# A change to a kernel

A Trainium2 kernel in Tile for eight cores. Each change is traced through the code before it is run; then its result is given, and at the end why.

## The reference

~~~python
import numpy as np
import jax
import jax.numpy as jnp
def _softmax(x, axis=-1):
    return jax.nn.softmax(x, axis=axis)
def _gelu(x):
    return jax.nn.gelu(x, approximate=True)
def _silu(x):
    return jax.nn.silu(x)
def _sigmoid(x):
    return jax.nn.sigmoid(x)
def _layernorm(x, axis=-1, eps=1e-05):
    m = jnp.mean(x, axis=axis, keepdims=True)
    v = jnp.var(x, axis=axis, keepdims=True)
    return (x - m) / jnp.sqrt(v + eps)
def _scatter_add(tgt, idx, src, axis=0):
    return tgt.at[idx].add(src)
def _segment_sum(src, seg, n):
    return jax.ops.segment_sum(src, seg, n)
kernel_name = 'mk_rec_standalone_d1_rec_r8_cd14e1'
def setup_float32(seed: int=0):
    np.random.seed(seed)
    _w = jnp.asarray
    def _rec_inputs():
        import jax
        import jax.numpy as jnp
        _rk = jax.random.key(0)
        r_F = -7.10856e-05 + 0.999911 * jax.random.normal(jax.random.fold_in(_rk, 1), (2048, 64, 128), jnp.float32)
        return r_F
    r_F = _rec_inputs()
    def _L0_rec_setup():
        import jax, jax.numpy as jnp
        import numpy as np
        B, NF, D = (1024, 64, 128)
        key = jax.random.key(0)
        k1, k2, k3, k4 = jax.random.split(key, 4)
        F = jax.random.normal(k1, (B, NF, D), dtype=jnp.float32)
        W = jax.random.normal(k2, (NF, NF, D), dtype=jnp.float32) * 0.05
        K_w = jax.random.normal(k3, (D, D), dtype=jnp.float32) * (1.0 / np.sqrt(D))
        Q_w = jax.random.normal(k4, (D, D), dtype=jnp.float32) * (1.0 / np.sqrt(D))
        return {'F': F, 'W': W, 'K_w': K_w, 'Q_w': Q_w}
    _L0_rec_all = _L0_rec_setup()
    _L0_rec_in = {k: v for k, v in _L0_rec_all.items() if k in ('W', 'K_w', 'Q_w')}
    del _L0_rec_all
    return {'r_F': r_F, 'L0_rec_W': _L0_rec_in['W'], 'L0_rec_K_w': _L0_rec_in['K_w'], 'L0_rec_Q_w': _L0_rec_in['Q_w']}
def reference_float32(r_F, L0_rec_W, L0_rec_K_w, L0_rec_Q_w):
    import jax
    import jax.numpy as jnp
    def _L0_rec_ref(F, W, K_w, Q_w):
        import jax, jax.numpy as jnp
        import numpy as np
        B, NF, D = (1024, 64, 128)
        Kf = jnp.einsum('bjd,ed->bje', F, K_w)
        S = jnp.einsum('bid,bjd->bij', F, Kf)
        out = jnp.einsum('bij,ijd->bid', S, W)
        out = out + jnp.einsum('bid,ed->bie', F, Q_w)
        return out
    y = _L0_rec_ref(r_F, L0_rec_W, L0_rec_K_w, L0_rec_Q_w)
    return y
_drawn_inputs = setup_float32
def setup_float32(seed=0):
    import zlib
    import numpy as np
    out = dict(_drawn_inputs(seed))
    spreads = {}
    factors = {}
    for name, (base, spread) in spreads.items():
        noise = np.random.default_rng([zlib.crc32(name.encode()), seed]).standard_normal(out[name].shape)
        drawn = base * np.exp(spread * noise) if base else spread * noise
        out[name] = jnp.asarray(drawn.astype(out[name].dtype))
    for name, factor in factors.items():
        out[name] = (out[name] * factor).astype(out[name].dtype)
    return out
def setup_inputs():
    return {k: jnp.asarray(v).astype(jnp.bfloat16) for k, v in setup_float32(0).items()}
def reference(**inputs):
    out = reference_float32(**{k: v.astype(jnp.float32) for k, v in inputs.items()})
    return jax.tree.map(lambda v: v.astype(jnp.bfloat16), out)
~~~

## The kernel

This version passes the check below.

~~~python
import contextlib
import numpy as np
from concourse import mybir
import concourse.bass as bass
from concourse.kernels.custom_comms.operand import get_peer_info
from concourse.libnrt import PhysicalAddress
from concourse.replica_groups import logical_to_physical_core_id
from concourse.masks import make_identity
BF = mybir.dt.bfloat16
F32 = mybir.dt.float32
NF, D = 64, 128
ROUNDS = [16] + [32] * 8
NE = 5
EARLY = sum(ROUNDS[:NE])
LATE = sum(ROUNDS[NE:])
RB = 3
def input_shard_spec():
    return {}
def diag(ap, step, n):
    l = [list(x) for x in ap.ap]
    return bass.AP(ap.tensor, ap.offset, l[:2] + [[step, n]] + l[2:])
def rank_pa(arm, rank):
    logical = arm.logical - arm.logical % 8 + rank
    phys = logical_to_physical_core_id(logical, arm.node_id_4)
    return PhysicalAddress.from_phys(phys, node_id=arm.node_id_4)
def kernel(tc, ins, outs):
    nc = tc.nc
    F, W, Kw, Qw = ins["r_F"], ins["L0_rec_W"], ins["L0_rec_K_w"], ins["L0_rec_Q_w"]
    out = outs[0]
    starts = np.cumsum([0] + ROUNDS)[:-1].tolist()
    NR = len(ROUNDS)
    with contextlib.ExitStack() as es:
        E = es.enter_context
        const = E(tc.sbuf_pool(name="const", bufs=1))
        fpool = E(tc.sbuf_pool(name="fpool", bufs=1))
        work = E(tc.sbuf_pool(name="work", bufs=2))
        loads = E(tc.sbuf_pool(name="loads", bufs=4))
        rpool = E(tc.sbuf_pool(name="rpool", bufs=1))
        psum = E(tc.psum_pool(name="psum", bufs=1))
        osb = [fpool.tile([128, nb // 2, D], BF, name=f"o{r}") for r, nb in enumerate(ROUNDS)]
        fts = {}
        def batch0(rank, r):
            if r < NE:
                return rank * EARLY + starts[r]
            return 8 * EARLY - LATE + rank * LATE + starts[r] - EARLY
        recv = [rpool.tile([128, 7, 16, D], BF, name=f"recv{k}") for k in range(RB)]
        wt = const.tile([128, 32, D], BF, name="wt")
        ksb = const.tile([128, D], BF, name="ksb")
        qsb = const.tile([128, D], BF, name="qsb")
        qT = const.tile([128, D], BF, name="qT")
        ident = const.tile([128, 128], BF, name="ident")
        warm = const.tile([128, 512], BF, name="warm")
        scr = const.tile([128, 8], BF, name="scr")
        def rows(x, b0, nb):
            if nb == 32:
                return x[b0:b0 + nb].rearrange("b (h t) d -> (b h) t d", t=16)
            return [x[b0:b0 + nb, k * 32:k * 32 + 32].rearrange("b (h t) d -> b h (t d)", t=4) for k in range(2)]
        def halves(buf):
            return [buf[:, k * 4:k * 4 + 4].rearrange("p t d -> p (t d)") for k in range(2)]
        fts[0] = fpool.tile([128, 8, D], BF, name="f0")
        fts[1] = loads.tile([128, 16, D], BF, name="f", tag="f")
        pid = nc.scalar.partition_id()
        lsem = {r: tc.alloc_semaphore(f"ld{r}") for r in range(2, NR)}
        def load_f(r):
            fts[r] = loads.tile([128, 16, D], BF, name="f", tag="f")
            n = ROUNDS[r]
            with tc.tile_critical(name=f"load{r}", done={(lsem[r], 16): [fts[r]]}):
                if r < NE:
                    nc.scalar.dma_start(out=fts[r][:], in_=rows(F[bass.ds(pid * EARLY + starts[r], n)], 0, n)
                                        ).then_inc(lsem[r], 16)
                else:
                    nc.scalar.dma_start(
                        out=fts[r][:], in_=rows(F[bass.ds(pid * LATE + batch0(0, r), n)], 0, n),
                        cond=(pid != 0), cond_hint=True).then_inc(lsem[r], 16)
        es.enter_context(tc.manual_schedule())
        def load_w(k, h, eng):
            i0 = k * 32 + h * 16
            eng.dma_start(out=wt[h * 64:h * 64 + 64, k * 16:k * 16 + 16],
                          in_=W[i0:i0 + 16].rearrange("i j d -> j i d"))
        NC = NR - RB
        cc = E(tc.collective(replica_groups=[list(range(8))], shared_outs=[x[:] for x in recv],
                             sems=NR + NC + 1, alternate_barrier_sems=True))
        make_identity(nc, ident[:])
        nc.vector.memset(warm[:], 0.0)
        nc.scalar.copy(scr[:], warm[:, 0:8])
        for arm in tc.SwitchCoreId([mybir.EngineType.SP], n=128):
            me = arm.logical % 8
            for k in range(2):
                nc.sync.dma_start(out=halves(fts[0])[k], in_=rows(F, batch0(me, 0), 16)[k])
            nc.sync.dma_start(out=ksb[:], in_=Kw[:, :])
            load_w(0, 0, nc.sync)
            load_w(0, 1, nc.sync)
            nc.sync.dma_start(out=qsb[:], in_=Qw[:, :])
            load_w(1, 0, nc.sync)
            load_w(1, 1, nc.sync)
            nc.sync.dma_start(out=fts[1][:], in_=rows(F, batch0(me, 1), 32))
        st = {16: [], 32: []}
        for nb, k in ((16, 0), (32, 0), (32, 1)):
            st[nb].append(const.tile([128, 32, 128], BF, name=f"st{nb}_{k}"))
        nc.vector.memset(st[16][0][:].bitcast(F32), 0.0)
        nc.gpsimd.memset(st[32][0][:].bitcast(F32), 0.0)
        nc.gpsimd.memset(st[32][1][:].bitcast(F32), 0.0)
        def evac(e, o, i):
            if e == 0:
                nc.vector.tensor_copy(o, i)
            else:
                nc.scalar.copy(o, i)
        pw = psum.tile([128, 512], F32, name="pw", tag="o1")
        def filler(n):
            for _ in range(n):
                nc.tensor.matmul(pw[:, 0:128], warm[:, 0:128], warm[:, 0:128], start=True, stop=True)
        filler(18)
        ctx = {}
        use = {nb: 0 for nb in st}
        def begin(r):
            nb = ROUNDS[r]
            c = dict(nb=nb, T=nb // 2, nih=128 // nb, A=64 // nb, g={})
            c["ft"] = work.tile([128, nb, 64], BF, name="ft", tag="ft")
            c["ftc"] = c["ft"][:].rearrange("d b i -> d (b i)")
            if nb == 32:
                v = c["ft"][:].rearrange("d b (h t) -> d (b h) t", t=16)
                c["cols"] = [v[:, :, t] for t in range(16)]
                c["grp"] = [v[:, :, k * 4:k * 4 + 4].rearrange("d p t -> d t p") for k in range(4)]
            else:
                v = c["ft"][:].rearrange("d b (k h t) -> d k b h t", k=2, t=4)
                c["grp"] = [v[:, k].rearrange("d b h t -> d t b h") for k in range(2)]
                c["fq"] = work.tile([128, 8, 128], BF, name="fq", tag="fq")
                c["cols"] = [c["fq"][:, t, :] for t in range(8)]
            c["S"] = st[nb][use[nb] % len(st[nb])]
            use[nb] += 1
            ctx[r] = c
        def TR(r, k):
            c = ctx[r]
            p = psum.tile([128, 4, 128], BF, name="pft", tag=f"ft{k % 2}")
            for t in range(4):
                nc.tensor.transpose(p[:, t, :], fts[r][:, k * 4 + t, :], ident[:])
            if c["nb"] == 32:
                evac(k % 2, c["grp"][k], p[:])
            else:
                evac(k % 2, c["grp"][k], p[:].rearrange("d t (b h) -> d t b h", h=8))
                nc.gpsimd.tensor_copy(c["fq"][:, k * 4:k * 4 + 4].rearrange("d t (b h) -> d t b h", h=8), c["grp"][k])
        def G(r, ch):
            c = ctx[r]
            pg = psum.tile([128, 512], F32, name="pg", tag=f"g{ch % 2}")
            nc.tensor.matmul(pg[:], ksb[:], c["ftc"][:, ch * 512:(ch + 1) * 512], start=True, stop=True)
            c["g"][ch] = work.tile([128, 512], BF, name="g", tag=f"g{ch % 2}")
            evac(ch % 2, c["g"][ch][:], pg[:])
        def SS(r, ch):
            c = ctx[r]
            A, e, g = c["A"], ch % 2, c["g"][ch]
            ps = psum.tile([128, 4, 128], F32, name="ps", tag=f"s{e}")
            for q in range(4):
                b = ch * 512 + q * 128
                nc.tensor.matmul(ps[:, q, :], c["ftc"][:, b:b + 128], g[:, q * 128:q * 128 + 128],
                                 start=(q == 0), stop=(q == 3))
            S = c["S"]
            for k in range(2):
                for bp in range(2):
                    for ihp in range(2):
                        hs = slice(ihp * 64, ihp * 64 + 64)
                        c0 = bp * 64 + k * 32 + ihp * 16
                        src = ps[bp * 64:bp * 64 + 64, :, c0:c0 + 16]
                        b0 = ch * 8 + bp
                        if A == 2:
                            dst = S[hs, k * 16:k * 16 + 16].rearrange("p u (b h) -> p h b u", h=4)[:, k * 2 + ihp, b0:ch * 8 + 8:2]
                            evac(e, dst, src)
                        else:
                            src = src.rearrange("p q (a t) -> p q a t", t=4)
                            base = S[hs, k * 16:k * 16 + 4].rearrange("p t (b h) -> p h b t", h=8)[:, ihp * 4, b0:ch * 8 + 8:2]
                            dst = diag(base, 4 * 128 + 1, 4)
                            evac(e, dst, src)
        def O(r, k):
            c = ctx[r]
            A, T = c["A"], c["T"]
            po = psum.tile([128, 4, 128], F32, name="po", tag=f"o{k % 2}")
            if c["nb"] == 32:
                ws = lambda t: [k * 4 + t, 16 + k * 4 + t]
            else:
                ws = lambda t: [k * 16 + a * 4 + t for a in range(4)]
            for t in range(4):
                for n, i in enumerate(ws(t)):
                    nc.tensor.matmul(po[:, t, :], c["S"][:, i, :], wt[:, i, :], start=(t == 0 and n == 0), stop=False)
            for t in range(4):
                nc.tensor.matmul(po[:, t, :], c["cols"][k * 4 + t], qT[:], start=False, stop=(t == 3))
            evac(k % 2, osb[r][:, k * 4:k * 4 + 4, :], po[:])
        def seq_tr(r):
            return [lambda k=k: TR(r, k) for k in range(ROUNDS[r] // 8)]
        def seq_gs(r):
            C = ROUNDS[r] // 8
            l = [lambda: G(r, 0)]
            for ch in range(1, C):
                l.append(lambda ch=ch: G(r, ch))
                l.append(lambda ch=ch: SS(r, ch - 1))
            l.append(lambda: SS(r, C - 1))
            return l
        begin(0)
        TR(0, 0)
        TR(0, 1)
        filler(5)
        G(0, 0)
        G(0, 1)
        pq = psum.tile([128, 128], BF, name="pq", tag="ft0")
        nc.tensor.transpose(pq[:], qsb[:], ident[:])
        filler(4)
        SS(0, 0)
        SS(0, 1)
        filler(4)
        nc.vector.tensor_copy(qT[:], pq[:])
        load_f(2)
        for r in range(NR):
            K = ROUNDS[r] // 8
            os_ = [lambda k=k: O(r, k) for k in range(K)]
            nxt = []
            if r + 1 < NR:
                begin(r + 1)
                nxt = seq_tr(r + 1) + seq_gs(r + 1)
            if r == 0:
                seq = os_ + nxt
            else:
                seq, n = [], len(nxt)
                for k in range(K):
                    seq.append(os_[k])
                    seq += nxt[k * n // K:(k + 1) * n // K]
            for j, x in enumerate(seq):
                x()
            if r + 3 < NR:
                load_f(r + 3)
        def store(rank, r, buf):
            nb = ROUNDS[r]
            dst = rows(out, batch0(rank, r), nb)
            if nb == 32:
                SP.dma_start(out=dst, in_=buf)
            else:
                for k in range(2):
                    SP.dma_start(out=dst[k], in_=halves(buf)[k])
        SP = nc.sync
        rs, cs, done = cc.sems[:NR], cc.sems[NR:NR + NC], cc.sems[-1]
        for arm in tc.SwitchCoreId([mybir.EngineType.Pool, mybir.EngineType.SP], n=128):
            me = arm.logical % 8
            if me == 0:
                infos = [(rank_pa(arm, q), get_peer_info(arm.pa, rank_pa(arm, q)).peer_dma_mask)
                         for q in range(1, 8)]
                tot = sum(bin(get_peer_info(pa, arm.pa).peer_dma_mask).count("1") for pa, _ in infos)
                cc.wait_entry_barrier(synchronizes=[x[:] for x in recv])
                def arrive(r):
                    cc.wait_inc(rs[r], tot, acquire=[recv[r % RB][:]])
                for r in range(RB):
                    arrive(r)
                for r in range(NR):
                    T = ROUNDS[r] // 2
                    buf = recv[r % RB]
                    if r < NE:
                        store(0, r, osb[r][:])
                    for q in range(1, 8):
                        store(q, r, buf[:, q - 1, 0:T])
                    if r < NC:
                        for pa, m in infos:
                            cc.remote_sem_update(cs[r], pid=pa.pnc, routing_id=pa.rid,
                                                 dma_engine_mask=m & -m, release=[buf[:]], local_sem=done)
                        arrive(r + RB)
                cc.wait_inc(done, 7 * NC, block_collective=True)
            else:
                dst = rank_pa(arm, 0)
                m = get_peer_info(arm.pa, dst).peer_dma_mask
                for r in range(NR):
                    T = ROUNDS[r] // 2
                    if r >= RB:
                        cc.wait_inc(cs[r - RB], 1, block_collective=True)
                    cc.remote_dma(recv[r % RB][:, me - 1, 0:T], osb[r][:], remote_sem=rs[r], pid=dst.pnc,
                                  routing_id=dst.rid, dma_engine_mask=m)
~~~

## The check

Each version is built for the chip and then run in the instruction-level simulator with its race detector on. The run must end, and the outputs must be finite and agree with the reference within bounds. A version can fail by a data race, a semaphore race, a deadlock, NaN or inf, wrong values, a read of memory that it has not written, or a refusal by the build. The simulator fills memory that was never written with NaN and refuses most reads of bytes that still belong to an earlier tile. Tile gives a tile its slot at its first write; tiles of one tag take their slots in the order in which the code first writes them, while other ready work may be reordered; a deadlock over slots is found when the kernel is built.

## Change 1, to the kernel above

~~~diff
--- before.py
+++ after.py
@@ -8,14 +8,20 @@
 from concourse.masks import make_identity
 BF = mybir.dt.bfloat16
 F32 = mybir.dt.float32
+ET = mybir.EngineType
 NF, D = 64, 128
-ROUNDS = [16] + [32] * 8
-NE = 5
+ROUNDS = [16, 16, 16] + [32] * 7
+NE = 6
+NR = len(ROUNDS)
+STARTS = np.cumsum([0] + ROUNDS)[:-1].tolist()
 EARLY = sum(ROUNDS[:NE])
 LATE = sum(ROUNDS[NE:])
 RB = 3
+FBUFS = 3
 def input_shard_spec():
     return {}
+def widx(x):
+    return ((x >> 2) & 1) * 16 + (x >> 3) * 4 + (x & 3)
 def diag(ap, step, n):
     l = [list(x) for x in ap.ap]
     return bass.AP(ap.tensor, ap.offset, l[:2] + [[step, n]] + l[2:])
@@ -23,83 +29,81 @@
     logical = arm.logical - arm.logical % 8 + rank
     phys = logical_to_physical_core_id(logical, arm.node_id_4)
     return PhysicalAddress.from_phys(phys, node_id=arm.node_id_4)
+def batch0(rank, r):
+    if r < NE:
+        return rank * EARLY + STARTS[r]
+    return 8 * EARLY - LATE + rank * LATE + STARTS[r] - EARLY
+def rows(x, b0, nb):
+    return x[b0:b0 + nb].rearrange("b (h t) d -> (b h) t d", t=nb // 2)
 def kernel(tc, ins, outs):
     nc = tc.nc
     F, W, Kw, Qw = ins["r_F"], ins["L0_rec_W"], ins["L0_rec_K_w"], ins["L0_rec_Q_w"]
     out = outs[0]
-    starts = np.cumsum([0] + ROUNDS)[:-1].tolist()
-    NR = len(ROUNDS)
     with contextlib.ExitStack() as es:
         E = es.enter_context
         const = E(tc.sbuf_pool(name="const", bufs=1))
-        fpool = E(tc.sbuf_pool(name="fpool", bufs=1))
-        work = E(tc.sbuf_pool(name="work", bufs=2))
-        loads = E(tc.sbuf_pool(name="loads", bufs=4))
+        opool = E(tc.sbuf_pool(name="opool", bufs=1))
+        work = E(tc.sbuf_pool(name="work", bufs=1))
+        loads = E(tc.sbuf_pool(name="loads", bufs=1))
         rpool = E(tc.sbuf_pool(name="rpool", bufs=1))
         psum = E(tc.psum_pool(name="psum", bufs=1))
-        osb = [fpool.tile([128, nb // 2, D], BF, name=f"o{r}") for r, nb in enumerate(ROUNDS)]
-        fts = {}
-        def batch0(rank, r):
-            if r < NE:
-                return rank * EARLY + starts[r]
-            return 8 * EARLY - LATE + rank * LATE + starts[r] - EARLY
+        osb = [opool.tile([128, nb // 2, D], BF, name=f"o{r}") for r, nb in enumerate(ROUNDS)]
         recv = [rpool.tile([128, 7, 16, D], BF, name=f"recv{k}") for k in range(RB)]
         wt = const.tile([128, 32, D], BF, name="wt")
+        wsh = const.tile([128, 4, D], BF, name="wsh")
         ksb = const.tile([128, D], BF, name="ksb")
         qsb = const.tile([128, D], BF, name="qsb")
         qT = const.tile([128, D], BF, name="qT")
         ident = const.tile([128, 128], BF, name="ident")
         warm = const.tile([128, 512], BF, name="warm")
         scr = const.tile([128, 8], BF, name="scr")
-        def rows(x, b0, nb):
-            if nb == 32:
-                return x[b0:b0 + nb].rearrange("b (h t) d -> (b h) t d", t=16)
-            return [x[b0:b0 + nb, k * 32:k * 32 + 32].rearrange("b (h t) d -> b h (t d)", t=4) for k in range(2)]
-        def halves(buf):
-            return [buf[:, k * 4:k * 4 + 4].rearrange("p t d -> p (t d)") for k in range(2)]
-        fts[0] = fpool.tile([128, 8, D], BF, name="f0")
-        fts[1] = loads.tile([128, 16, D], BF, name="f", tag="f")
+        fts = {}
+        def f_tile(r):
+            T = ROUNDS[r] // 2
+            bufs = 3 if T == 8 else FBUFS
+            fts[r] = loads.tile([128, T, D], BF, name=f"f{T}", tag=f"f{T}", bufs=bufs)
+        n_first = sum(1 for nb in ROUNDS[:NE] if nb == 16) + FBUFS
+        n_first = min(n_first, NE)
+        for r in range(n_first):
+            f_tile(r)
         pid = nc.scalar.partition_id()
-        lsem = {r: tc.alloc_semaphore(f"ld{r}") for r in range(2, NR)}
+        lsem = {r: tc.alloc_semaphore(f"ld{r}") for r in range(n_first, NR)}
         def load_f(r):
-            fts[r] = loads.tile([128, 16, D], BF, name="f", tag="f")
+            f_tile(r)
             n = ROUNDS[r]
             with tc.tile_critical(name=f"load{r}", done={(lsem[r], 16): [fts[r]]}):
                 if r < NE:
-                    nc.scalar.dma_start(out=fts[r][:], in_=rows(F[bass.ds(pid * EARLY + starts[r], n)], 0, n)
-                                        ).then_inc(lsem[r], 16)
+                    nc.scalar.dma_start(
+                        out=fts[r][:], in_=rows(F[bass.ds(pid * EARLY + STARTS[r], n)], 0, n)).then_inc(lsem[r], 16)
                 else:
                     nc.scalar.dma_start(
                         out=fts[r][:], in_=rows(F[bass.ds(pid * LATE + batch0(0, r), n)], 0, n),
                         cond=(pid != 0), cond_hint=True).then_inc(lsem[r], 16)
-        es.enter_context(tc.manual_schedule())
-        def load_w(k, h, eng):
-            i0 = k * 32 + h * 16
-            eng.dma_start(out=wt[h * 64:h * 64 + 64, k * 16:k * 16 + 16],
-                          in_=W[i0:i0 + 16].rearrange("i j d -> j i d"))
+        E(tc.manual_schedule())
         NC = NR - RB
-        cc = E(tc.collective(replica_groups=[list(range(8))], shared_outs=[x[:] for x in recv],
-                             sems=NR + NC + 1, alternate_barrier_sems=True))
+        cc = E(tc.collective(replica_groups=[list(range(8))], shared_outs=[x[:] for x in recv] + [wt[:]],
+                             sems=NR + NC + 2, alternate_barrier_sems=True))
+        rs, cs, done, wsem = cc.sems[:NR], cc.sems[NR:NR + NC], cc.sems[-2], cc.sems[-1]
         make_identity(nc, ident[:])
         nc.vector.memset(warm[:], 0.0)
         nc.scalar.copy(scr[:], warm[:, 0:8])
-        for arm in tc.SwitchCoreId([mybir.EngineType.SP], n=128):
+        st = {nb: [const.tile([128, 32, 128], BF, name=f"st{nb}_{k}") for k in range(2)] for nb in (16, 32)}
+        nc.vector.memset(st[16][0][:], 0.0)
+        nc.gpsimd.memset(st[16][1][:], 0.0)
+        for arm in tc.SwitchCoreId([ET.SP], n=128):
             me = arm.logical % 8
-            for k in range(2):
-                nc.sync.dma_start(out=halves(fts[0])[k], in_=rows(F, batch0(me, 0), 16)[k])
+            nc.sync.dma_start(out=fts[0][:], in_=rows(F, batch0(me, 0), 16))
+            for h in range(2):
+                i0 = h * 32 + (me % 4) * 8 + (me // 4) * 4
+                nc.sync.dma_start(out=wsh[h * 64:h * 64 + 64], in_=W[i0:i0 + 4].rearrange("i j d -> j i d"))
             nc.sync.dma_start(out=ksb[:], in_=Kw[:, :])
-            load_w(0, 0, nc.sync)
-            load_w(0, 1, nc.sync)
             nc.sync.dma_start(out=qsb[:], in_=Qw[:, :])
-            load_w(1, 0, nc.sync)
-            load_w(1, 1, nc.sync)
-            nc.sync.dma_start(out=fts[1][:], in_=rows(F, batch0(me, 1), 32))
-        st = {16: [], 32: []}
-        for nb, k in ((16, 0), (32, 0), (32, 1)):
-            st[nb].append(const.tile([128, 32, 128], BF, name=f"st{nb}_{k}"))
-        nc.vector.memset(st[16][0][:].bitcast(F32), 0.0)
-        nc.gpsimd.memset(st[32][0][:].bitcast(F32), 0.0)
-        nc.gpsimd.memset(st[32][1][:].bitcast(F32), 0.0)
+            for r in range(1, n_first):
+                nc.sync.dma_start(out=fts[r][:], in_=rows(F, batch0(me, r), ROUNDS[r]))
+        inc = cc.remote_dma_broadcast_einops(wt[:].rearrange("p (r u) d -> p r (u d)", r=8),
+                                             wsh[:].rearrange("p u d -> p (u d)"),
+                                             remote_sem=wsem, repeat="R p f -> S p R f")
+        cc.wait_inc(wsem, inc, acquire=[wt[:]])
         def evac(e, o, i):
             if e == 0:
                 nc.vector.tensor_copy(o, i)
@@ -109,137 +113,115 @@
         def filler(n):
             for _ in range(n):
                 nc.tensor.matmul(pw[:, 0:128], warm[:, 0:128], warm[:, 0:128], start=True, stop=True)
-        filler(18)
         ctx = {}
-        use = {nb: 0 for nb in st}
         def begin(r):
             nb = ROUNDS[r]
             c = dict(nb=nb, T=nb // 2, nih=128 // nb, A=64 // nb, g={})
-            c["ft"] = work.tile([128, nb, 64], BF, name="ft", tag="ft")
+            c["ft"] = work.tile([128, nb, 64], BF, name="ft", tag="ft", bufs=3)
             c["ftc"] = c["ft"][:].rearrange("d b i -> d (b i)")
-            if nb == 32:
-                v = c["ft"][:].rearrange("d b (h t) -> d (b h) t", t=16)
-                c["cols"] = [v[:, :, t] for t in range(16)]
-                c["grp"] = [v[:, :, k * 4:k * 4 + 4].rearrange("d p t -> d t p") for k in range(4)]
-            else:
-                v = c["ft"][:].rearrange("d b (k h t) -> d k b h t", k=2, t=4)
-                c["grp"] = [v[:, k].rearrange("d b h t -> d t b h") for k in range(2)]
-                c["fq"] = work.tile([128, 8, 128], BF, name="fq", tag="fq")
-                c["cols"] = [c["fq"][:, t, :] for t in range(8)]
-            c["S"] = st[nb][use[nb] % len(st[nb])]
-            use[nb] += 1
+            c["ftf"] = c["ft"][:].rearrange("d b (h t) -> d (b h) t", t=c["T"])
+            c["S"] = st[nb][sum(1 for x in ROUNDS[:r] if x == nb) % 2]
             ctx[r] = c
         def TR(r, k):
             c = ctx[r]
             p = psum.tile([128, 4, 128], BF, name="pft", tag=f"ft{k % 2}")
             for t in range(4):
                 nc.tensor.transpose(p[:, t, :], fts[r][:, k * 4 + t, :], ident[:])
-            if c["nb"] == 32:
-                evac(k % 2, c["grp"][k], p[:])
-            else:
-                evac(k % 2, c["grp"][k], p[:].rearrange("d t (b h) -> d t b h", h=8))
-                nc.gpsimd.tensor_copy(c["fq"][:, k * 4:k * 4 + 4].rearrange("d t (b h) -> d t b h", h=8), c["grp"][k])
+            evac(k % 2, c["ftf"][:, :, k * 4:k * 4 + 4].rearrange("d p t -> d t p"), p[:])
         def G(r, ch):
             c = ctx[r]
             pg = psum.tile([128, 512], F32, name="pg", tag=f"g{ch % 2}")
             nc.tensor.matmul(pg[:], ksb[:], c["ftc"][:, ch * 512:(ch + 1) * 512], start=True, stop=True)
-            c["g"][ch] = work.tile([128, 512], BF, name="g", tag=f"g{ch % 2}")
+            c["g"][ch] = work.tile([128, 512], BF, name="g", tag=f"g{ch % 2}", bufs=2)
             evac(ch % 2, c["g"][ch][:], pg[:])
         def SS(r, ch):
             c = ctx[r]
-            A, e, g = c["A"], ch % 2, c["g"][ch]
+            A, T, nih, e, g = c["A"], c["T"], c["nih"], ch % 2, c["g"][ch]
             ps = psum.tile([128, 4, 128], F32, name="ps", tag=f"s{e}")
             for q in range(4):
                 b = ch * 512 + q * 128
                 nc.tensor.matmul(ps[:, q, :], c["ftc"][:, b:b + 128], g[:, q * 128:q * 128 + 128],
                                  start=(q == 0), stop=(q == 3))
-            S = c["S"]
-            for k in range(2):
+            n = T // (2 if r == 0 else 1)
+            for t0 in range(0, T, n):
                 for bp in range(2):
                     for ihp in range(2):
                         hs = slice(ihp * 64, ihp * 64 + 64)
-                        c0 = bp * 64 + k * 32 + ihp * 16
-                        src = ps[bp * 64:bp * 64 + 64, :, c0:c0 + 16]
+                        c0 = bp * 64 + ihp * 32
+                        src = ps[bp * 64:bp * 64 + 64, :, c0:c0 + 32].rearrange(
+                            "p q (a t) -> p q a t", a=A)[:, :, :, t0:t0 + n]
                         b0 = ch * 8 + bp
-                        if A == 2:
-                            dst = S[hs, k * 16:k * 16 + 16].rearrange("p u (b h) -> p h b u", h=4)[:, k * 2 + ihp, b0:ch * 8 + 8:2]
-                            evac(e, dst, src)
-                        else:
-                            src = src.rearrange("p q (a t) -> p q a t", t=4)
-                            base = S[hs, k * 16:k * 16 + 4].rearrange("p t (b h) -> p h b t", h=8)[:, ihp * 4, b0:ch * 8 + 8:2]
-                            dst = diag(base, 4 * 128 + 1, 4)
-                            evac(e, dst, src)
+                        base = c["S"][hs, t0:t0 + n].rearrange("p t (b h) -> p h b t", h=nih)[
+                            :, ihp * A, b0:ch * 8 + 8:2]
+                        evac(e, diag(base, T * 128 + 1, A), src)
         def O(r, k):
             c = ctx[r]
-            A, T = c["A"], c["T"]
+            A, T, S = c["A"], c["T"], c["S"]
             po = psum.tile([128, 4, 128], F32, name="po", tag=f"o{k % 2}")
-            if c["nb"] == 32:
-                ws = lambda t: [k * 4 + t, 16 + k * 4 + t]
-            else:
-                ws = lambda t: [k * 16 + a * 4 + t for a in range(4)]
             for t in range(4):
-                for n, i in enumerate(ws(t)):
-                    nc.tensor.matmul(po[:, t, :], c["S"][:, i, :], wt[:, i, :], start=(t == 0 and n == 0), stop=False)
+                for a in range(A):
+                    x = a * T + k * 4 + t
+                    nc.tensor.matmul(po[:, t, :], S[:, x, :], wt[:, widx(x), :], start=(t == 0 and a == 0), stop=False)
             for t in range(4):
-                nc.tensor.matmul(po[:, t, :], c["cols"][k * 4 + t], qT[:], start=False, stop=(t == 3))
+                nc.tensor.matmul(po[:, t, :], c["ftf"][:, :, k * 4 + t], qT[:], start=False, stop=(t == 3))
             evac(k % 2, osb[r][:, k * 4:k * 4 + 4, :], po[:])
-        def seq_tr(r):
-            return [lambda k=k: TR(r, k) for k in range(ROUNDS[r] // 8)]
-        def seq_gs(r):
-            C = ROUNDS[r] // 8
-            l = [lambda: G(r, 0)]
-            for ch in range(1, C):
-                l.append(lambda ch=ch: G(r, ch))
-                l.append(lambda ch=ch: SS(r, ch - 1))
-            l.append(lambda: SS(r, C - 1))
-            return l
+        def C(r):
+            return ROUNDS[r] // 8
+        filler(18)
         begin(0)
         TR(0, 0)
         TR(0, 1)
-        filler(5)
+        filler(6)
         G(0, 0)
         G(0, 1)
+        filler(8)
+        SS(0, 0)
+        SS(0, 1)
+        begin(1)
+        TR(1, 0)
+        TR(1, 1)
         pq = psum.tile([128, 128], BF, name="pq", tag="ft0")
         nc.tensor.transpose(pq[:], qsb[:], ident[:])
-        filler(4)
-        SS(0, 0)
-        SS(0, 1)
-        filler(4)
         nc.vector.tensor_copy(qT[:], pq[:])
-        load_f(2)
+        zero = warm[:].unsqueeze(1).to_broadcast([128, 8, 512])
+        for k in range(2):
+            nc.vector.tensor_copy(st[32][k][:].rearrange("p (a b) d -> p a (b d)", a=8), zero)
+        G(1, 0)
+        def spread(lists):
+            items = []
+            for j, l in enumerate(lists):
+                for i, x in enumerate(l):
+                    items.append(((i + (j + 1) / (len(lists) + 1)) / len(l), j, x))
+            return [x for _, _, x in sorted(items, key=lambda z: z[:2])]
+        loaded = n_first
         for r in range(NR):
-            K = ROUNDS[r] // 8
-            os_ = [lambda k=k: O(r, k) for k in range(K)]
-            nxt = []
+            ss, tr, o, g = [], [], [], []
             if r + 1 < NR:
-                begin(r + 1)
-                nxt = seq_tr(r + 1) + seq_gs(r + 1)
-            if r == 0:
-                seq = os_ + nxt
-            else:
-                seq, n = [], len(nxt)
-                for k in range(K):
-                    seq.append(os_[k])
-                    seq += nxt[k * n // K:(k + 1) * n // K]
-            for j, x in enumerate(seq):
-                x()
-            if r + 3 < NR:
-                load_f(r + 3)
+                ss = [lambda ch=ch: SS(r + 1, ch) for ch in range(C(r + 1))]
+                g = [lambda ch=ch: G(r + 1, ch) for ch in range(1, C(r + 1))]
+            if r + 2 < NR:
+                begin(r + 2)
+                tr = [lambda k=k: TR(r + 2, k) for k in range(C(r + 2))]
+            o = [lambda k=k: O(r, k) for k in range(C(r))]
+            n = max(len(ss), len(tr), len(o))
+            for c in range(n):
+                for l in (ss, tr, o):
+                    for x in l[c * len(l) // n:(c + 1) * len(l) // n]:
+                        x()
+                if c < len(g):
+                    g[c]()
+            if r + 2 < NR:
+                G(r + 2, 0)
+            if loaded < NR and r >= 1:
+                load_f(loaded)
+                loaded += 1
+        SP = nc.sync
         def store(rank, r, buf):
-            nb = ROUNDS[r]
-            dst = rows(out, batch0(rank, r), nb)
-            if nb == 32:
-                SP.dma_start(out=dst, in_=buf)
-            else:
-                for k in range(2):
-                    SP.dma_start(out=dst[k], in_=halves(buf)[k])
-        SP = nc.sync
-        rs, cs, done = cc.sems[:NR], cc.sems[NR:NR + NC], cc.sems[-1]
-        for arm in tc.SwitchCoreId([mybir.EngineType.Pool, mybir.EngineType.SP], n=128):
+            SP.dma_start(out=rows(out, batch0(rank, r), ROUNDS[r]), in_=buf)
+        for arm in tc.SwitchCoreId([ET.Pool, ET.SP], n=128):
             me = arm.logical % 8
             if me == 0:
-                infos = [(rank_pa(arm, q), get_peer_info(arm.pa, rank_pa(arm, q)).peer_dma_mask)
-                         for q in range(1, 8)]
+                infos = [(rank_pa(arm, q), get_peer_info(arm.pa, rank_pa(arm, q)).peer_dma_mask) for q in range(1, 8)]
                 tot = sum(bin(get_peer_info(pa, arm.pa).peer_dma_mask).count("1") for pa, _ in infos)
                 cc.wait_entry_barrier(synchronizes=[x[:] for x in recv])
                 def arrive(r):
~~~

### Trace

1. Hunks in order.
 - Constants: `ROUNDS` becomes three 16s and seven 32s, `NE` 6, `NR` 10; new `FBUFS` and `widx`.
 - `batch0` and `rows` move out; `rows` uses `t=nb // 2` for both sizes; `halves` goes.
 - Pools: `opool`, tags `f8`/`f16` with `bufs=3`, new `wsh`; six tiles are made up front; `lsem` covers rounds 6..9.
 - Collective: `wt` joins `shared_outs`, `NR + NC + 2` semaphores, a W shard load, a broadcast, a wait on `wsem`.
 - `st`: two tiles per size; the 32s are zeroed by Vector copies from `warm`.
 - `begin`, `TR`, `SS`, `O`: one layout for both sizes, `fq` gone, `ft` in three slots.
 - Main loop: SS(r+1), TR(r+2) and O(r) interleaved.
 - Store: one DMA per tile.

2. Does the batch split still cover the output? EARLY = 48 + 96 = 144 and LATE = 128. Late rows of rank 1 start at 1152 - 128 + 128 = 1152; rank 7 ends at 1024 + 896 + 128 = 2048. Rank 0 stores only r < 6, rows 0..143. All 2048 rows are covered once.

3. Is `rows` right at 16? "(b h) t d" with t=8 gives 16*8 = 128 partitions and eight rows, matching `[128, 8, D]`, `osb[r]` and `buf[:, q - 1, 0:T]`. Token i = h*8 + t.

4. Space: o 34816, recv 86016, work 3*4096 + 4096 = 16384, loads 6144 + 12288 = 18432; const is wt 8192, wsh 1024, four 256s, warm 1024, scr about 32, st 32768, so 44064. The sum is 199712 bytes, against about 212992 usable by the Trainium skill (SBUF). More than 12 KiB remain.

5. Where does each W row land? Rank r loads i0 = h*32 + (r%4)*8 + (r//4)*4, so after the broadcast wt[half h, r*4+u] holds W[h*32 + (r%4)*8 + (r//4)*4 + u]. For x = 13, `widx` = 16 + 4 + 1 = 21: r = 5, u = 1, row = 8 + 4 + 1 = 13. For x = 31: 16 + 12 + 3 = 31: r = 7, u = 3, row 24 + 4 + 3 = 31. For x = 4: index 16, r = 4, row 4. The permutation agrees, provided the helper puts rank R's block in slot R, as `repeat="R p f -> S p R f"` writes it.

6. Does `SS` put scores where `O` reads them? At nb=32, A=2, T=16, the source is 32 columns from `bp*64 + ihp*32`, split (a t). The destination base is h = ihp*2, t0.., with a diagonal step 16*128 + 1: x grows by 16 and column h by 1. At nb=16, A=4, T=8, the step is 8*128 + 1 from h = ihp*4. So i = ihp*32 + a*T + t sits at row x = a*T + t, column b*nih + ihp*A + a. `diag` yields [p, b, a, t], the order of the source. For r = 0, n = 4 gives t0 = 0 and 4; otherwise one pass. `O` sums x = a*T + k*4 + t with wt[widx(x)]; only the a belonging to column h is nonzero.

7. Are the zeros there? st[16] is memset on Vector and GpSimd. For st[32], `zero` is [128,8,512] and the destination "p (a b) d -> p a (b d)" at a=8 is [128,8,512] too. `warm` was zeroed earlier; these copies precede SS(3) in loop r=2. Rounds of one size write identical positions, so reuse leaves the zeros alone. Rounds 0,1,2 take st16 0,1,0; SS(2) is in loop 1, after O(0) in loop 0.

8. Is the transposed layout consistent? `ftf` "d b (h t) -> d (b h) t" merges b and h with stride T (64 = nih*T). `TR` writes columns t of that view; `O` takes `ftf[:, :, k*4+t]`, a stationary operand with element step T. `G` reads `ftc` after every TR of that round: G(1,0) follows TR(1,1), G(r+2,0) follows the loop body. Every byte of `ft` is then written.

9. Slots, loop by loop.
 - r=0: n=2: SS(1,0), TR(2,0), O(0,0), G(1,1); then SS(1,1), TR(2,1), O(0,1); G(2,0).
 - r=1: n=4; two-element lists fire at c=1 and c=3; G(2,1) comes at c=0, before SS(2,1) at c=3; G(3,0).
 - r=5 (middle): SS(6,c), TR(7,c), O(5,c), G(6,c+1); G(7,0).
 - r=9: O only.
 `ft` holds r, r+1, r+2 live; TR(r+2) takes the slot of r-1, last read in O(r-1). For `g0`, G(r+1,2) follows SS(r+1,0), and two slots suffice. No tile's first write precedes the last read of the tile it replaces.

10. PSUM: tags ft0, ft1, g0, g1, s0, s1, o0, o1 fill eight banks. `pw` in o1 serves only fillers, all before O. `pq` in ft0 follows TR(1,0) and is read into qT before TR(2,0). In `po`, only the first matmul has start; by the Trainium skill (PSUM) it clears the bank's bits, so the other t columns overwrite first and then add. Each bank has one open group.

11. Loads: load_f(6) follows loop r=1, whose TR(3) was the last read of the slot; 7, 8, 9 follow r=2, 3, 4, with TR(4), TR(5), TR(6) already issued. All four fall under `cond=(pid != 0)`. On rank 0, rounds 6..9 then compute on slots whose load is skipped. Does that reach an output? `if r < NE: store(0, ...)` keeps it out, and the `done={(lsem[r], 16): [fts[r]]}` declaration names the tile as that block's result. How a skipped DMA meets 16 is not in the printed lines.

12. Semaphores: rs 0..9, cs 10..16, done 17, wsem 18 of 19; distinct. cs is waited for r = 3..9 as cs[0..6]; rank 0 updates r < 7 and arrives up to rs[9]; done expects 49.

13. Can the wsem wait block work that others need? Every core issues its broadcast before its own wait. If the wait sits on Pool, the later Pool work is only the tail: `fq` copies are gone, st[32] went to Vector, and the st[16][1] memset comes earlier. `wsh` is filled on SP with no wait ahead of it. No cycle follows.

14. Is the remote write into `wt` safe against a peer's earlier use? `wt` lies in a bufs=1 const pool, has no local writer left, is in `shared_outs`, and its first reader O(0) follows `acquire=[wt[:]]`. How the helper takes the entry barrier, and how the later `wait_entry_barrier` on rank 0 behaves after it, is not printed.

15. Weighing: arithmetic, layouts, slots, banks and counts all close. The riskiest new access is the broadcast into every core's `wt`, closed by `cc.wait_inc(wsem, inc, acquire=[wt[:]])`. What remains open is helper behaviour around the barrier, where a race or refusal would show first. A pass is forecast.

Verdict before the run: it passes the check (chance of passing: 73 in 100).

### Result

The version passed the check.

## Why change 1 passed

A near version produced NaN or inf:

~~~text
concourse.bass_interp.WorkerFailure: Worker process crashed during simulation: 1 (exit code 1)
Worker 1 raised bass_rust.NonfiniteError: pft_2001 has 65536 nan elements, 100%
~~~

From that version to this one:

~~~diff
--- before.py
+++ after.py
@@ -18,5 +18,5 @@
 LATE = sum(ROUNDS[NE:])
 RB = 3
-FBUFS = 4
+FBUFS = 3
 def input_shard_spec():
     return {}
~~~

The weak place is the conditional load. `load_f(r)` for r >= `NE` issues its DMA with `cond=(pid != 0)`, so rank 0 skips rounds 6 to 9 yet still runs `TR` on those tiles. `if r < NE: store(0, r, osb[r][:])` keeps those results out of the output, but a NaN on the way also fails the check. The slots must therefore already hold finite bytes.

`FBUFS = 3` ensures that. The early 32-row rounds are 3, 4 and 5, loaded unconditionally on SP, and they fill all three `f16` slots. Rounds 6, 7 and 8 inherit those slots, and round 9 inherits round 6's. `done={(lsem[r], 16): [fts[r]]}` only says at which count the section has finished with each tile; the pass shows the old bytes were not refused.

With `FBUFS = 4`, `n_first = min(n_first, NE)` is still 6, so only three of four slots receive data. Round 6 takes the fourth, never written on rank 0, and the simulator's NaN fill reaches the transpose. `pft_2001 has 65536 nan elements, 100%` fits: 128 × 4 × 128 = 65536. The instruction is likely `TR(6, 0)` and Worker 1 likely the core with `pid` 0; neither is printed.

The earlier kernel had four `f` slots, filled unconditionally by rounds 1 to 4. The deciding rule is the check's NaN fill; the slot count comes from the code.

On a chip. No chip run of this version is shown, and a pass in the simulator leaves that open.

The trace in hindsight. The forecast was right. Step 11 came closest: it found rank 0's skipped loads and asked "Does that reach an output?", answering with the store guard. That guard is true but not enough, because a NaN in `pft` fails the run whether or not it is ever stored. The step tied the slots to `TR(3)`, `TR(4)` and `TR(5)` for reuse, but never asked what bytes a skipped slot holds. Step 15 then ranked the `wt` broadcast as riskiest. Steps 13 and 14 rested on helper behaviour not printed; by default `cc.wait_inc` only declares the count, so the `wsem` wait itself holds no engine and guards this core's later accesses to `wt`. The pass settles, for the simulator, the barrier doubt of step 14 and the skipped-count doubt of step 11.

To carry over. When a load is conditional and the transposes that read its tile are not, count the slots of its tag against the unconditional loads that fill them first; a guarded store does not protect intermediates from never-written bytes.
